# A change to a kernel

A Trainium2 kernel in raw Bass. Each change is traced through the code before it is run; then its result is given, and at the end why.

## The inputs

From the reference program:

~~~python
kernel_name = 'mk_sandwich_d1_jaxref_r4_d12b7d'
~~~

The reference program's inputs, by name, type and shape:

~~~text
L0_attn_query: float32 [8, 1024, 256]
L0_attn_mask: int32 [2, 512]
L0_attn_q_w: float32 [256, 256]
L0_attn_q_b: float32 [256]
L0_attn_k_w: float32 [256, 256]
L0_attn_k_b: float32 [256]
L0_attn_v_w: float32 [256, 256]
L0_attn_v_b: float32 [256]
L0_attn_out_w: float32 [256, 256]
L0_attn_out_b: float32 [256]
L0_ffn_gate_w: float32 [16, 256]
L0_ffn_w_gate: float32 [16, 256, 128]
L0_ffn_w_up: float32 [16, 256, 128]
L0_ffn_w_down: float32 [16, 128, 256]
L0_ffn_sw_gate: float32 [256, 128]
L0_ffn_sw_up: float32 [256, 128]
L0_ffn_sw_down: float32 [128, 256]
~~~

## The kernel

This version passes the check below. Parts that the changes do not touch are left out, as marked.

~~~python
import concourse.bass as bass
from concourse import mybir
from contextlib import ExitStack
BATCHES, SEQ, D = 8, 1024, 256
HEADS = 16
DH = D // HEADS
CH = 128
CHUNKS = SEQ // CH
HALF = SEQ // 2
HC = HALF // CH
KD = D // 128
QUADS = HEADS // 4
STEPS = 2 * QUADS
UNITS = STEPS * CHUNKS
RING = 3
VW = 2 * DH
EXPERTS, HID, TOPK = 16, 128, 8
ALL_E = EXPERTS + 1
TOKENS = BATCHES * SEQ
GROUP = 512
GROUPS = TOKENS // GROUP
EPS = 1e-5
RSQRT_SEED = 0x5F3759DF
RECIP_SEED = 0x7EF311C7
# ... lines 25 to 27 left out
ALU = mybir.AluOpType
ACT = mybir.ActivationFunctionType
AX_X = mybir.AxisListType.X
PARTS = [(0, 0), (1, 0), (0, 1)]
JOBS = {
    23: ("XT", 1, 0, None), 24: ("XT", 1, 1, None), 27: ("XT", 1, 2, None), 28: ("XT", 1, 3, None),
}
for _s in range(STEPS):
    JOBS[8 * _s + 1] = ("SH", 0, _s + 1, None)
for _kind, _off, _i, _at in (
        ("OP", -1, 0, (5, 6, 7, 8)), ("OP", -1, 2, (15, 16, 20, 21)),
        ("QK", 1, 0, (29, 30, 31, 32, 35, 36, 37, 38)), ("V", 1, 0, (39, 40, 43, 44, 45, 46, 47, 48)),
        ("QK", 1, 4, (51, 52, 53, 54, 55, 56, 59, 60))):
    for _n, _u in enumerate(_at):
        JOBS[_u] = (_kind, _off, _i + _n // 2, _n % 2)
X_STATS = {0: 0, 2: 1, 5: 2, 6: 3, 7: 4, 8: 5, 9: 6, 10: 7}
A_STATS = {14: (0, 0), 15: (0, 1), 17: (0, 2), 20: (0, 3), 30: (1, 0), 32: (1, 1), 36: (1, 2), 38: (1, 3)}
SPLITS = {39: (0, 0, 0), 46: (0, 1, 0), 3: (-1, 0, 1), 11: (-1, 1, 1)}
RECIPS = {27: (0, 0, 0), 35: (0, 1, 0), 59: (0, 0, 1), 4: (-1, 1, 1)}
SEEDS = {16: "x", 21: "a0", 40: "a1"}
FIRST_JOBS = [("XT", i) for i in range(4)] + [("QK", i) for i in range(8)]
PER_BATCH = {"XT": 4, "QK": 8, "V": 4, "SH": 8, "OP": 4}
def skipped(job, first, last):
    kind, off, i, part = job
    return off == -1 and first or off == 1 and last or last and kind == "SH" and i == STEPS
def wait_apart(engine, semaphore, value, passed):
    engine.wait_ge(semaphore, value)
    engine.sem_inc(passed, 1)
def both_stages(nc, x, x1, wq, wk, wv, wo, biases, ob, ident_dram, out, comb_dram, gate_w, w_gate, w_up, w_down,
# ... lines 57 to 60 left out
    GC = GROUP // CH
    WC = 3 * D
    ctx = ExitStack()
    with ctx:
        def sb(name, shape, dt=F32):
            return ctx.enter_context(nc.sbuf_tensor(name, shape, dt))
        def sem(name):
            return ctx.enter_context(nc.semaphore(name))
        ident = sb("ident", [128, 128])
        def region():
            return nc.sbuf_base
# ... lines 72 to 92 left out
        def projected(B, m):
            return first_parts if isinstance(B, int) and B == 0 and m == 1 else qk_parts
        def half_of(B, i, w):
            half, n = i // 2 % 2, i % 2
            return projected(B, i // 4)[:, 2 * n + w, half * HALF:(half + 1) * HALF]
        q_stack = [[qk_stack[q][:, p, 0, :] for p in range(2)] for q in range(QUADS)]
        k_stack = [[qk_stack[q][:, p, 1, :] for p in range(2)] for q in range(QUADS)]
# ... lines 100 to 123 left out
        with ExitStack() as banks:
            def pb(name, shape):
                return banks.enter_context(nc.psum_tensor(name, shape, F32))
# ... lines 127 to 130 left out
        with ExitStack() as banks:
            y_bank = banks.enter_context(nc.psum_tensor("y_bank", [128, GC, D], F32))
            u_last = banks.enter_context(nc.psum_tensor("u_bank1", [128, GROUP], F32))
            g_bank = [banks.enter_context(nc.psum_tensor(f"g_bank{i}", [128, GROUP], F32)) for i in range(2)]
            u_bank = [banks.enter_context(nc.psum_tensor("u_bank0", [128, GROUP], F32)), u_last]
# ... lines 136 to 172 left out
        job_read = {k: sem(f"{k}_read") for k in PER_BATCH}
        job_hi = {k: sem(f"{k}_hi") for k in ("XT", "QK")}
        seed_order = [("x", 0), ("x", 1)]
        for B in range(BATCHES):
            seed_order += ([("x", B + 2)] if B + 2 < BATCHES else []) + [("a0", B), ("a1", B)]
        def seed_no(chain, B):
            return seed_order.index((chain, B))
        def nth(kind, B, i):
            return B * PER_BATCH[kind] + (i + 1)
        GATHER_INC = 16 * 2 * 4
        def split_no(B, f, k):
            return 4 * B + 2 * k + f
        STACK_INC = 16 * (4 * 3 + 2)
        def over(place, used, name, shape, dt=F32):
            return nc.alloc_sbuf_tensor_at(name, shape, dt, offset=place + used)
        W_BYTES = 4 * ALL_E * WC
# ... lines 189 to 199 left out
        K = 1024
# ... lines 201 to 227 left out
        E = {n: sem(n) for n in names}
# ... lines 229 to 231 left out
        LN = GC + 12
        ROUTE = 1 + 2 * GC + 4
        LAST = BATCHES - 1
        EARLY = 12
        def lg4(part):
            return job_bank[:, 0:GC * 2 * EXPERTS].rearrange("p (c w e) -> p c w e", c=GC, w=2)[:, :, part, :]
        block = ctx.enter_context(nc.Block())
        @block.sync
        def _(sp):
# ... lines 241 to 247 left out
            def load_x(B):
                wait_apart(sp, job_ready["XT"], nth("XT", B - 1, 3), passed["sp"])
                sp.dma_start(x_in[:, :, :], xv[:, bass.ds(B * CHUNKS, CHUNKS), :]).then_inc(x_loaded, 16)
            def load_stack(B, q, first):
                m = q // 2
                sp.wait_ge(job_read["QK"], nth("QK", B, 4 * m + 3))
                if not first:
                    sp.wait_ge(st_ready, 4 * (UNITS * (B - 1) + 16 * (q + 1)))
# ... lines 256 to 264 left out
            def load_shift(B, s):
                q, f = (s // 2) % QUADS, s % 2
                sp.wait_ge(job_read["SH"], nth("SH", B, s))
                for j in range(4):
                    row = 64 * (j % 2) + 32
                    sp.dma_start(q_stack[q][j // 2][row:row + 1, f * HALF:(f + 1) * HALF].bitcast(F32),
                                 shift_row[f][HC * j:HC * (j + 1), :].bitcast(F32)).then_inc(shift_loaded, 16)
            def gather(B, s):
                q, f = s // 2, s % 2
                if q % 2 == 0 and B + q > 0:
                    sp.wait_ge(ctx_split, split_no(B, f, 0) + 1 if q else split_no(B - 1, f, 1) + 1)
                sp.wait_ge(o_stored, STEPS * B + s + 1)
                for j in range(4):
                    to = 64 * (q % 2) + DH * j
                    sp.dma_start(o_part[f][to:to + DH, :], o_sb[32 * j:32 * j + DH, :]).then_inc(gathered, 16)
                    sp.dma_start(sum_part[f][to:to + DH, :], o_sb[32 * j + DH:32 * j + 2 * DH, :]).then_inc(gathered, 16)
            def load_residual(B, f):
                wait_apart(sp, x1_stored, 16 * (2 * B + f + 1), passed["sp"])
                sp.dma_start(x_res[:, :, :], xv[:, bass.ds(B * CHUNKS + f * HC, HC), :]).then_inc(res_loaded, 16)
            def store_x1(B, f):
                wait_apart(sp, x1_ready, 2 * B + f + 2, passed["sp"])
                sp.dma_start(x1v[:, bass.ds(B * CHUNKS + f * HC, HC), :], x_res[:, :, :]).then_inc(x1_stored, 16)
# ... lines 287 to 307 left out
            def f_load_x(g):
                sp.wait_ge(x1_stored, 16 * (g + 2))
                if g == 0:
                    sp.wait_ge(v_copied, QUADS * BATCHES)
                sp.dma_start(fx_in[:, :, :], x1v[:, bass.ds(g * GC, GC), :]).then_inc(E["f_x_loaded"], 16)
            def store_comb(g):
                wait_apart(sp, E["cbT_read"], g + 1, f_passed["sp"])
                sp.dma_start(comb_dram[:, bass.ds(g * GROUP, GROUP)], combT[:, :]).then_inc(E["comb_stored"], 16)
# ... lines 316 to 325 left out
            def load_res(g):
                wait_apart(sp, E["out_stored"], 16 * (g + 1), f_passed["sp"])
                if g == 0:
                    sp.wait_ge(ctx_split, 4 * BATCHES)
                sp.dma_start(fx_res[:, :, :], x1v[:, bass.ds(g * GC, GC), :]).then_inc(E["f_res_loaded"], 16)
            def store_out(g):
                wait_apart(sp, E["out_ready"], g + 2, f_passed["sp"])
                sp.dma_start(outv[:, bass.ds(g * GC, GC), :], fx_res[:, :, :]).then_inc(E["out_stored"], 16)
# ... lines 334 to 415 left out
        def _(pe):
            mm = nc.tensor.matmul
            before = []
            def st(U, s, kc, j, new_step):
                q, f, p, e, tile = s // 2, s % 2, j // 2, j % 2, 4 * U + j
                if new_step is not None:
                    pe.wait_ge(shift_loaded, 64 * (new_step + 1))
                if tile >= RING:
                    pe.wait_ge(exp_done, tile - RING + 1)
                rows = slice(64 * e, 64 * e + 64)
                mm(st_bank[tile % RING][:, :], k_stack[q][p][rows, kc * CH:(kc + 1) * CH],
                   q_stack[q][p][rows, f * HALF:(f + 1) * HALF], start=True, stop=True).then_inc(st_ready, 1)
            def smax(S, s, kc, half, e):
                q, f = s // 2, s % 2
                p, c = kc // HC, kc % HC
                tok = f * HALF + c * CH
                n = 32 * S + 4 * kc + 2 * half + e
                if n >= RING:
                    pe.wait_ge(smax_read, n - RING + 1)
                rows = slice(64 * e, 64 * e + 64)
                mm(sm_bank[n % RING][:, :], q_stack[q][p][rows, tok:tok + CH],
                   k_stack[q][p][rows, half * HALF:(half + 1) * HALF], start=True, stop=True).then_inc(smax_ready, 1)
            def pv(U, S, s, kc):
                q = s // 2
                if kc == 0 and not (isinstance(S, int) and S == 0):
                    pe.wait_ge(o_stored, S)
                pe.wait_ge(exp_done, 4 * U + 4)
                for j in range(4):
                    last = mm(o_bank[32 * j:32 * j + 32, :], v_quad[q][:, kc, VW * j:VW * j + 32],
                              probs[0 if kc % 2 == 0 else 1][:, j, :], start=(kc == 0), stop=(kc == CHUNKS - 1))
                last.then_inc(pv_done, 1)
            def job(kind, B, i, part=None, job_bank=job_bank, banks=1, before=before):
                if part != 1:
                    if len(before) == banks:
                        pe.wait_ge(*before.pop(0))
                    before.append((job_read[kind], nth(kind, B, i)))
                parts = (0, 1) if part is None else (part,)
                if kind == "XT":
                    half, k = i // 2, i % 2
                    pe.wait_ge(x_normed, B * CHUNKS + HC * (half + 1))
                    for c in range(HC):
                        last = nc.tensor.transpose(job_bank[:, c * CH:(c + 1) * CH],
                                                   x_in[:, half * HC + c, k * 128:(k + 1) * 128], ident[:, :])
                elif kind == "QK":
                    m, half, n = i // 4, i // 2 % 2, "qk"[i % 2]
                    if part != 1:
                        pe.wait_ge(job_read["XT"], nth("XT", B, 2 * half + 1))
                    for k in parts:
                        for t, (a, w) in enumerate(PARTS):
                            last = mm(job_bank[:, :], w_parts[n][w][:, k, m * 128:(m + 1) * 128],
                                      xT[a][:, k, half * HALF:(half + 1) * HALF],
                                      start=(k == 0 and t == 0), stop=(k == KD - 1 and t == len(PARTS) - 1))
                elif kind == "V":
                    if part != 1:
                        pe.wait_ge(job_read["XT"], nth("XT", B, 3))
                    steps = [(k, a, w) for k in range(KD) for a, w in PARTS]
                    for c in [2 * i + n for n in parts]:
                        for t, (k, a, w) in enumerate(steps):
                            last = mm(job_bank[:, (c % 2) * D:(c % 2 + 1) * D], xT[a][:, k, c * CH:(c + 1) * CH],
                                      w_parts["v"][w][:, k, :], start=(t == 0), stop=(t == len(steps) - 1))
                elif kind == "SH":
                    pe.wait_ge(row_max_ready, nth("SH", B, i))
                    last = nc.tensor.transpose(job_bank[0:4 * HC, 0:CH], row_max[:, :], ident[:, :])
                else:
                    f, h = i // 2, i % 2
                    if part != 1:
                        pe.wait_ge(ctx_split, split_no(B, f, 1) + 1)
                    steps = [(k, a, w) for k in range(KD) for a, w in PARTS]
                    for c in [2 * h + n for n in parts]:
                        for t, (k, a, w) in enumerate(steps):
                            last = mm(job_bank[:, (c % 2) * D:(c % 2 + 1) * D], cT[f][a][:, k, c * CH:(c + 1) * CH],
                                      w_parts["o"][w][:, k, :], start=(t == 0), stop=(t == len(steps) - 1))
                if part != 0:
                    last.then_inc(job_ready[kind], 1)
            READ = {"XT": "xT_read", "LG": "lg_read", "CB": "cbT_read", "GT": "gT_read"}
            NTH = {"XT": KD, "LG": 1, "CB": 1, "GT": KD}
            def take_bank(kind, g, i):
                if before:
                    pe.wait_ge(*before.pop())
                before.append((E[READ[kind]], NTH[kind] * g + i + 1))
            def xt(g, par, k):
                take_bank("XT", g, k)
                pe.wait_ge(E["f_x_normed"], GC * (g + 1))
                for c in range(GC):
                    last = nc.tensor.transpose(job_bank[:, c * CH:(c + 1) * CH], fx_in[:, c, k * 128:(k + 1) * 128], ident[:, :])
                last.then_inc(E["xT_ready"], 1)
# ... lines 502 to 516 left out
            def cbt(g):
                take_bank("CB", g, 0)
                pe.wait_ge(E["route_chain"], ROUTE * (g + 1))
                for c in range(GC):
                    last = nc.tensor.transpose(job_bank[0:EXPERTS, c * CH:(c + 1) * CH], comb[:, c, :], ident[:, :])
                last.then_inc(E["cbT_ready"], 1)
            def gu(g, par, e, first):
                n = ALL_E * g + e
                if first and e < EARLY:
                    pe.wait_ge(E["w_split"], e + 1)
                elif first:
                    pe.wait_ge(E["w_split_late"], e - EARLY + 1)
                if n == 0:
                    pe.wait_ge(smax_read, 4 * UNITS * BATCHES)
                if n == 1:
                    pe.wait_ge(exp_done, 4 * UNITS * BATCHES)
                if e == 0:
                    pe.wait_ge(E["xT_read"], KD * (g + 1))
                if not (isinstance(n, int) and n < 2):
                    pe.wait_ge(E["gated_done"], n - 1)
                i = (e + par) % 2
                steps = [(k, a, b) for k in range(KD) for a, b in PARTS]
                for bank, col in ((g_bank[i], 0), (u_bank[i], D)):
                    for t, (k, a, b) in enumerate(steps):
                        last = mm(bank[:, :], w_exp[b][:, e, col + k * HID:col + (k + 1) * HID], fxT[par][a][:, k, :],
                                  start=(t == 0), stop=(t == len(steps) - 1))
                last.then_inc(E["gu_ready"], 1)
            def down(g, par, e):
                n = ALL_E * g + e
                pe.wait_ge(E["h_ready"], n + 1)
                if e == 0 and not (isinstance(g, int) and g == 0):
                    pe.wait_ge(E["y_stored"], 2 * g)
                i = (e + par) % 2
                for c in range(GC):
                    for t, (a, b) in enumerate(PARTS):
                        last = mm(y_bank[:, c, :], h[i][a][:, c * CH:(c + 1) * CH], w_exp[b][:, e, 2 * D:3 * D],
                                  start=(e == 0 and t == 0 and c % 2 == 0), stop=(e == ALL_E - 1 and t == 2),
                                  skip_group_check=True)
                last.then_inc(E["down_done"], 1)
            def gate_transposed(k):
                take_bank("GT", 0, k)
                pe.wait_ge(E["gate_ready"], 1)
                nc.tensor.transpose(job_bank[:, 0:EXPERTS], gate_raw[:, k * 128:(k + 1) * 128],
                                    ident[0:EXPERTS, 0:EXPERTS]).then_inc(E["gT_ready"], 1)
            pe.wait_ge(const_loaded, 16 * 8)
            for n, (kind, i) in enumerate(FIRST_JOBS):
                if (kind, i) == ("QK", 0):
                    pe.wait_ge(weights_split, 9)
                job(kind, 0, i, job_bank=first_bank[n % 2], banks=2)
            pe.wait_ge(job_read["QK"], nth("QK", 0, 7))
            before.clear()
            pe.wait_ge(stack_loaded[0], STACK_INC)
            for S in range(2):
                for n in range(4 * CHUNKS):
                    smax(S, S, n // 4, n // 2 % 2, n % 2)
                if S == 0:
                    job("SH", 0, 0)
            for i in range(4):
                job("V", 0, i, job_bank=first_bank[(i + 1) % 2], banks=2)
            before.pop(0)
            for j in range(RING):
                st(0, 0, 0, j, 0)
            def batch(b, first, last):
                for u in range(UNITS):
                    s, kc = u // CHUNKS, u % CHUNKS
                    U, S = UNITS * b + u, STEPS * b + s
                    maxima = s + 2 < STEPS or not last
                    if kc == 0 and s % 2 == 0:
                        if maxima:
                            B2 = b if s < 6 else b + 1
                            pe.wait_ge(stack_loaded[(s // 2 + 1) % QUADS], STACK_INC * (B2 + 1))
                        pe.wait_ge(v_copied, QUADS * b + s // 2 + 1)
                    def maximum(half, e):
                        if maxima:
                            smax(S + 2, (s + 2) % STEPS, kc, half, e)
                    def scores(j):
                        if u + 1 < UNITS:
                            st(U + 1, (u + 1) // CHUNKS, (u + 1) % CHUNKS, j, S + 1 if kc == CHUNKS - 1 else None)
                        elif not last:
                            st(U + 1, 0, 0, j, S + 1)
                    if u == 0 and first:
                        st(U, s, kc, 3, None)
                    scores(0)
                    scores(1)
                    maximum(0, 0)
                    if last and u == UNITS - 1:
                        gu(0, 0, 0, True)
                    pv(U, S, s, kc)
                    maximum(0, 1)
                    scores(2)
                    maximum(1, 0)
                    scores(3)
                    if u in JOBS and not skipped(JOBS[u], first, last):
                        kind, off, i, part = JOBS[u]
                        job(kind, b + off, i, part)
                    maximum(1, 1)
                    if last:
                        if u in (45, 47):
                            gate_transposed((u - 45) // 2)
                        if u in (50, 52):
                            xt(0, 0, (u - 50) // 2)
                        if u == 54:
                            lg(0, 0)
                        if u == 59:
                            cbt(0)
            for b in range(BATCHES):
                batch(b, b == 0, b == BATCHES - 1)
            gu(0, 0, 1, True)
            before_o = [(o_stored, STEPS * BATCHES)]
            def group(g, par, first, last):
                for e in range(ALL_E):
                    if e + 2 < ALL_E:
                        gu(g, par, e + 2, first)
                    elif not last:
                        gu(g + 1, 1 - par, e + 2 - ALL_E, False)
                    if not last and e in (4, 5):
                        xt(g + 1, 1 - par, e - 4)
                    if not last and e == 7:
                        lg(g + 1, 1 - par)
                    if not last and e == 12:
                        cbt(g + 1)
                    if first and e in (3, 6, 10, 11):
                        job("OP", LAST, {3: 0, 6: 1, 10: 2, 11: 3}[e], job_bank=o_bank, before=before_o)
                    down(g, par, e)
            for g in range(GROUPS):
                group(g, g % 2, g == 0, g == GROUPS - 1)
        @block.scalar
        def _(act):
            def job(kind, B, i, job_bank=job_bank):
                act.wait_ge(job_ready[kind], nth(kind, B, i))
                if kind == "XT":
                    half, k = i // 2, i % 2
                    if not (isinstance(B, int) and B == 0):
                        act.wait_ge(job_ready["V"], nth("V", B - 1, 3))
                    nc.scalar.activation(xT[0][:, k, half * HALF:(half + 1) * HALF], job_bank[:, :],
                                         ACT.Identity).then_inc(job_hi["XT"], 1)
                elif kind == "QK":
                    m, n = i // 4, i % 2
                    if B > 0 and i % 4 == 0:
                        for q in ((2, 3) if m == 0 else (0, 1)):
                            act.wait_ge(stack_loaded[q], STACK_INC * (B + m))
                    nc.scalar.activation(half_of(B, i, 0), job_bank[:, :],
                                         ACT.Identity, bias=bias[:, n, m:m + 1]).then_inc(job_hi["QK"], 1)
                elif kind == "V":
                    if i == 0 and not (isinstance(B, int) and B == 0):
                        act.wait_ge(v_copied, QUADS * B)
                    nc.scalar.activation(v_stage[:, 2 * i:2 * i + 2, :, :],
                                         job_bank[:, :].rearrange("p (c h d) -> p c h d", c=2, h=HEADS),
                                         ACT.Copy).then_inc(job_read["V"], 1)
                elif kind == "OP":
                    f, h = i // 2, i % 2
                    if h == 0 and B > 0:
                        act.wait_ge(x1_ready, 2 * B + f)
                    nc.scalar.activation(attn_out[f][:, 2 * h:2 * h + 2, :],
                                         job_bank[:, :].rearrange("p (c d) -> p c d", c=2),
                                         ACT.Copy).then_inc(job_read["OP"], 1)
            act.wait_ge(weights_split, 9)
            act.wait_ge(bias_set, 2)
            for n, (kind, i) in enumerate(FIRST_JOBS):
                job(kind, 0, i, first_bank[n % 2])
            for i in range(4):
                job("V", 0, i, first_bank[(i + 1) % 2])
            def store_o(S):
                act.wait_ge(pv_done, CHUNKS * S)
                if S > 1:
                    act.wait_ge(gathered, GATHER_INC * (S - 1))
                nc.scalar.activation(o_sb[:, :], o_bank[:, :], ACT.Copy).then_inc(o_stored, 1)
            def split_hi(B, f, k):
                act.wait_ge(divided, split_no(B, f, k) + 1)
                if B > 0:
                    act.wait_ge(job_ready["OP"], nth("OP", B - 1, 2 * f + 1))
                nc.scalar.activation(cT[f][0][:, k, :], o_part[f][:, :], ACT.Identity,
                                     bias=bias[:, 2, k:k + 1]).then_inc(ctx_hi, 1)
            a_ = nc.scalar.activation
            def weight_hi(e):
                if e == 0:
                    for q in (2, 3):
                        act.wait_ge(stack_loaded[q], STACK_INC * BATCHES)
                act.wait_ge(w_loaded[e], 48)
                a_(w_exp[0][:, e, :], f_w_raw[:, e, :], ACT.Copy).then_inc(E["w_hi_ready"], 1)
            def xt_hi(g, par, k):
                act.wait_ge(E["xT_ready"], KD * g + k + 1)
                if not (isinstance(g, int) and g < 2):
                    act.wait_ge(E["gu_ready"], ALL_E * (g - 1))
                a_(fxT[par][0][:, k, :], job_bank[:, :], ACT.Identity).then_inc(E["xT_hi_ready"], 1)
# ... lines 702 to 711 left out
            def small_logits(g):
                act.wait_ge(E["lg_ready"], g + 1)
                if g > 0:
                    act.wait_ge(E["lg_summed"], g)
                a_(lg_small[:, :, :], lg4(1), ACT.Copy).then_inc(E["lg_small_read"], 1)
            def tanh(g):
                act.wait_ge(E["lg_read"], g + 1)
                if not (isinstance(g, int) and g == 0):
                    act.wait_ge(E["route_chain"], ROUTE * g)
                a_(scores[:, :, :], logits[:, :, :], ACT.Tanh, scale=0.5).then_inc(E["tanh_ready"], 1)
            def silu(g, par, e):
                n = ALL_E * g + e
                act.wait_ge(E["gu_ready"], n + 1)
                if not (isinstance(n, int) and n < 2):
                    act.wait_ge(E["gated_done"], n - 1)
                i = (e + par) % 2
                a_(gate_act[i][:, :], g_bank[i][:, :], ACT.Silu).then_inc(E["silu_done"], 1)
            def h_hi(g, par, e):
                n = ALL_E * g + e
                if e < EXPERTS:
                    act.wait_ge(E["h_done"], EXPERTS * g + e + 1)
                else:
                    act.wait_ge(E["gated_done"], n + 1)
                if not (isinstance(n, int) and n < 2):
                    act.wait_ge(E["down_done"], n - 1)
                i = (e + par) % 2
                a_(h[i][0][:, :], h32[i][:, :], ACT.Copy).then_inc(E["h_hi_done"], 1)
            def store_y(g):
                act.wait_ge(E["down_done"], ALL_E * (g + 1))
                act.wait_ge(E["out_ready"], g + 1)
                for i in range(2):
                    a_(y[:, 2 * i:2 * i + 2, :], y_bank[:, 2 * i:2 * i + 2, :], ACT.Copy).then_inc(E["y_stored"], 1)
            def gate_squares():
                act.wait_ge(E["f_const_loaded"], 16)
                a_(x_sq[0:EXPERTS, :], gate_raw[:, :], ACT.Square, accum_out=gate_n[:, 0:1]).then_inc(E["gate_sq_ready"], 1)
            def gT_hi(k):
                act.wait_ge(E["gT_ready"], k + 1)
                a_(gT[0][:, k, :], job_bank[:, 0:EXPERTS], ACT.Identity).then_inc(E["gT_hi"], 1)
            def batch(b, first, last):
                for u in range(UNITS):
                    s, kc = u // CHUNKS, u % CHUNKS
                    U, S = UNITS * b + u, STEPS * b + s
                    for j in range(4):
                        act.wait_ge(st_ready, 4 * U + j + 1)
                        if j == 0 and U == 0:
                            act.wait_ge(stack_loaded[2], STACK_INC)
                            act.wait_ge(stack_loaded[3], STACK_INC)
                        if j == 0 and U >= 2:
                            act.wait_ge(pv_done, U - 1)
                        nc.scalar.activation(probs[kc % 2][:, j, :], st_bank[(4 * U + j) % RING][:, :],
                                             ACT.Exp).then_inc(exp_done, 1)
                    if kc == 0 and not (first and s == 0):
                        store_o(S)
                    if u - 1 in JOBS and not skipped(JOBS[u - 1], first, last):
                        kind, off, i, part = JOBS[u - 1]
                        if kind in ("XT", "QK", "V", "OP") and part != 0:
                            job(kind, b + off, i)
                    if u in SPLITS and not (first and SPLITS[u][0]):
                        off, f, k = SPLITS[u]
                        split_hi(b + off, f, k)
                    if last:
                        if u in (21, 23, 25, 27, 29, 31):
                            weight_hi((u - 21) // 2)
                        if u in (37, 38, 40, 41, 42, 43):
                            weight_hi({37: 6, 38: 7, 40: 8, 41: 9, 42: 10, 43: 11}[u])
                        if u == 22:
                            gate_squares()
                        if u in (44, 45, 47, 48):
                            squares(0, {44: 0, 45: 1, 47: 2, 48: 3}[u])
                        if u in (46, 48):
                            gT_hi((u - 46) // 2)
                        if u in (51, 53):
                            xt_hi(0, 0, (u - 51) // 2)
                        if u == 55:
                            small_logits(0)
                        if u == 56:
                            tanh(0)
            for b in range(BATCHES):
                batch(b, b == 0, b == BATCHES - 1)
            store_o(STEPS * BATCHES)
            def group(g, par, first, last):
                for e in range(ALL_E):
                    silu(g, par, e)
                    if e == 1 and not first:
                        store_y(g - 1)
                    if first and 1 <= e <= ALL_E - EARLY:
                        weight_hi(EARLY + e - 1)
                    if first and e in (3, 9):
                        split_hi(LAST, e // 9, 1)
                    if first and e in (5, 8, 12, 13):
                        job("OP", LAST, {5: 0, 8: 1, 12: 2, 13: 3}[e], o_bank)
                    if not last:
                        if e in (5, 6):
                            squares(g + 1, 2 * (e - 5))
                            squares(g + 1, 2 * (e - 5) + 1)
                        if e in (6, 7):
                            xt_hi(g + 1, 1 - par, e - 6)
                        if e == 9:
                            small_logits(g + 1)
                        if e == 11:
                            tanh(g + 1)
                    h_hi(g, par, e)
            for g in range(GROUPS):
                group(g, g % 2, g == 0, g == GROUPS - 1)
            store_y(GROUPS - 1)
        @block.vector
        def _(dve):
            v = nc.vector
            def ln_x_stats(B, c):
                if c == 0:
                    dve.wait_ge(x_loaded, 16 * (B + 1))
                    if B > 0:
                        dve.wait_ge(x_normed, CHUNKS * B)
                v.bn_stats(stats[:, c, :], x_in[:, c, :]).then_inc(stats_x_done, 1)
            def ln_x_aggr(B, c):
                wait_apart(dve, stats_x_done, CHUNKS * B + c + 1, passed["dve"])
                v.bn_aggr(mv_x[:, c, :], stats[:, c, :]).then_inc(mean_x_ready, 1)
            def ln_a_stats(B, f, c):
                wait_apart(dve, op_biased, PER_BATCH["OP"] * B + 2 * f + c // 2 + 1, passed["dve"])
                if B > 0 and c == 0:
                    dve.wait_ge(x1_ready, 2 * B + f)
                v.bn_stats(stats_a[f][:, c, :], attn_out[f][:, c, :]).then_inc(stats_a_done, 1)
            def ln_a_aggr(B, f, c):
                wait_apart(dve, stats_a_done, HC * (2 * B + f) + c + 1, passed["dve"])
                v.bn_aggr(mv_a[f][:, c, :], stats_a[f][:, c, :]).then_inc(mean_a_ready, 1)
            def seed(n, var, mv, dst):
                v.tensor_scalar(var, mv, EPS, None, ALU.add).then_inc(seed_chain, 1)
                dve.wait_ge(seed_chain, 3 * n + 1)
                v.tensor_scalar(dst.bitcast(I32), var.bitcast(I32), 1, None,
                                ALU.logical_shift_right).then_inc(seed_chain, 1)
                dve.wait_ge(seed_chain, 3 * n + 2)
                v.tensor_scalar(dst.bitcast(I32), dst.bitcast(I32), -1, RSQRT_SEED, ALU.mult,
                                ALU.add).then_inc(seed_chain, 1)
            def seed_x(B):
                dve.wait_ge(mean_x_ready, CHUNKS * (B + 1))
                seed(seed_no("x", B), var_x[:, :], mv_x[:, :, 1], rstd_x[:, :])
            def seed_a(B, f):
                dve.wait_ge(mean_a_ready, HC * (2 * B + f + 1))
                seed(seed_no(f"a{f}", B), var_a[f][:, :], mv_a[f][:, :, 1], rstd_a[f][:, :])
            def reduce(S, s, kc, half):
                f = s % 2
                p, c = kc // HC, kc % HC
                for e in range(2):
                    n = 32 * S + 4 * kc + 2 * half + e
                    dve.wait_ge(smax_ready, n + 1)
                    v.reduce_max(score_max[f][:, HC * (2 * p + e) + c, half:half + 1], sm_bank[n % RING][:, :],
                                 AX_X).then_inc(smax_read, 1)
            def combine_maxima(S, f):
                dve.wait_ge(smax_read, 32 * (S + 1))
                if not (isinstance(S, int) and S == 0):
                    dve.wait_ge(job_ready["SH"], S)
                v.tensor_tensor(row_max[:, :], score_max[f][:, :, 0], score_max[f][:, :, 1],
                                ALU.max).then_inc(row_max_ready, 1)
            def job(kind, B, i, job_bank=job_bank):
                if kind in ("XT", "QK"):
                    dve.wait_ge(job_hi[kind], nth(kind, B, i))
                    if kind == "XT":
                        half, k = i // 2, i % 2
                        at = (slice(None), k, slice(half * HALF, (half + 1) * HALF))
                        v.tensor_tensor(xT[1][at], job_bank[:, :], xT[0][at].bitcast(F32),
                                        ALU.subtract).then_inc(job_read[kind], 1)
                    else:
                        m, n = i // 4, i % 2
                        v.scalar_tensor_tensor(half_of(B, i, 1), job_bank[:, :], bias[:, n, m:m + 1],
                                               half_of(B, i, 0).bitcast(F32), ALU.add,
                                               ALU.subtract).then_inc(job_read[kind], 1)
                    return
                if kind in ("V", "OP"):
                    return
                dve.wait_ge(job_ready[kind], nth(kind, B, i))
                if kind == "SH":
                    f = i % 2
                    S = STEPS * B + i
                    if not (isinstance(S, int) and S < 2):
                        dve.wait_ge(shift_loaded, 64 * (S - 1))
                    v.tensor_scalar(shift_row[f][:, :], job_bank[0:4 * HC, 0:CH], -1.0, None,
                                    ALU.mult).then_inc(job_read["SH"], 1)
            def sum_recip(B, f, k):
                dve.wait_ge(gathered, GATHER_INC * (STEPS * B + 4 * k + 2 + f + 1))
                n = split_no(B, f, k)
                if n:
                    dve.wait_ge(divided, n)
                v.tensor_scalar(recip[:, :].bitcast(I32), sum_part[f][:, :].bitcast(I32), -1, RECIP_SEED,
                                ALU.mult, ALU.add).then_inc(recip_begun, 1)
            def split_lo(B, f, k):
                dve.wait_ge(ctx_hi, split_no(B, f, k) + 1)
                v.scalar_tensor_tensor(cT[f][1][:, k, :], o_part[f][:, :], bias[:, 2, k:k + 1],
                                       cT[f][0][:, k, :].bitcast(F32), ALU.add, ALU.subtract).then_inc(ctx_split, 1)
            def weight_lo(e):
                dve.wait_ge(E["w_hi_ready"], e + 1)
                v.tensor_tensor(w_exp[1][:, e, :], f_w_raw[:, e, :], w_exp[0][:, e, :].bitcast(F32),
                                ALU.subtract).then_inc(E["w_split_late"], 1)
            def rsqrt_step(n, dst, var_, source, guard, tmp, chain, base):
# ... lines 905 to 928 left out
            def ln_rstd(g, n):
                if n == 0:
                    dve.wait_ge(E["f_mean_ready"], GC * (g + 1))
                rsqrt_step(n, f_rstd[:, :], f_var[:, :], f_mv[:, :, 1], (EPS, ALU.add), f_newton[:, :],
                           E["ln_chain"], LN * g + GC)
            def norm_step(g, n):
                if n == 0:
                    dve.wait_ge(E["sq_ready"], GC * (g + 1))
                    if not (isinstance(g, int) and g == 0):
                        dve.wait_ge(E["lg_read"], g)
                rsqrt_step(n, rnorm[:, :, 0], n2[:, :], n2[:, :], (1e-24, ALU.max), newton_n[:, :],
                           E["norm_chain"], 12 * g)
            def xt_lo(g, par, k):
                dve.wait_ge(E["xT_hi_ready"], KD * g + k + 1)
                v.tensor_tensor(fxT[par][1][:, k, :], job_bank[:, :], fxT[par][0][:, k, :].bitcast(F32),
                                ALU.subtract).then_inc(E["xT_read"], 1)
            def sum_logits(g):
                dve.wait_ge(E["lg_small_read"], g + 1)
                if g > 0:
                    dve.wait_ge(E["tanh_ready"], g)
                v.tensor_tensor(logits[:, :, :], lg4(0), lg_small[:, :, :], ALU.add).then_inc(E["lg_summed"], 1)
            def scale_logits(g):
                dve.wait_ge(E["norm_chain"], 12 * (g + 1))
                dve.wait_ge(E["lg_summed"], g + 1)
                v.tensor_tensor(logits[:, :, :], logits[:, :, :], rnorm[:, :, :].to_broadcast([128, GC, EXPERTS]),
                                ALU.mult).then_inc(E["lg_read"], 1)
# ... lines 955 to 979 left out
            def cbt_copy(g):
                dve.wait_ge(E["cbT_ready"], g + 1)
                if not (isinstance(g, int) and g == 0):
                    dve.wait_ge(E["comb_stored"], 16 * g)
                v.tensor_copy(combT[:, :], job_bank[0:EXPERTS, :]).then_inc(E["cbT_read"], 1)
# ... lines 985 to 989 left out
                    dve.wait_ge(E["h_ready"], n - 1)
                if e < EXPERTS:
                    v.tensor_tensor(h32[i][:, :], gate_act[i][:, :], u_bank[i][:, :], ALU.mult).then_inc(E["gated_done"], 1)
                    dve.wait_ge(E["gated_done"], n + 1)
                    dve.wait_ge(cb_loaded[e % 4], 16 * (EXPERTS // 4 * g + e // 4 + 1))
                    v.tensor_tensor(h32[i][:, :], h32[i][:, :], cb[e % 4][:, :], ALU.mult).then_inc(E["h_done"], 1)
                else:
                    v.tensor_tensor(h32[i][:, :], gate_act[i][:, :], u_bank[i][:, :], ALU.mult).then_inc(E["gated_done"], 1)
            def h_lo(g, par, e):
                n = ALL_E * g + e
                i = (e + par) % 2
                dve.wait_ge(E["h_hi_done"], n + 1)
                v.tensor_tensor(h[i][1][:, :], h32[i][:, :], h[i][0][:, :].bitcast(F32),
                                ALU.subtract).then_inc(E["h_ready"], 1)
            def y_stats(g, chunks):
                dve.wait_ge(E["y_stored"], 2 * (g + 1))
                for c in chunks:
                    v.bn_stats(stats_y[:, c, :], y[:, c, :]).then_inc(E["y_chain"], 1)
                for c in chunks:
                    wait_apart(dve, E["y_chain"], LN * g + c + 1, f_passed["dve"])
                    v.bn_aggr(mv_y[:, c, :], stats_y[:, c, :]).then_inc(E["y_mean_ready"], 1)
            def y_rstd(g, n):
                if n == 0:
                    dve.wait_ge(E["y_mean_ready"], GC * (g + 1))
                rsqrt_step(n, rstd_y[:, :], var_y[:, :], mv_y[:, :, 1], (EPS, ALU.add), newton_y[:, :],
                           E["y_chain"], LN * g + GC)
            def gate_step(n):
                if n == 0:
                    dve.wait_ge(E["gate_sq_ready"], 1)
                if n < 12:
                    rsqrt_step(n, gate_n[:, 1:2], gate_n[:, 0:1], gate_n[:, 0:1], (1e-24, ALU.max), gate_n[:, 2:3],
                               E["gate_chain"], 0)
                else:
                    dve.wait_ge(E["gate_chain"], 12)
                    v.tensor_scalar(gate_raw[:, :], gate_raw[:, :], gate_n[:, 1:2], None, ALU.mult).then_inc(E["gate_ready"], 1)
            def gT_lo(k):
                dve.wait_ge(E["gT_hi"], k + 1)
                v.tensor_tensor(gT[1][:, k, :], job_bank[:, 0:EXPERTS], gT[0][:, k, :].bitcast(F32),
                                ALU.subtract).then_inc(E["gT_read"], 1)
            def group_0(u):
                if 24 <= u < 28:
                    ln_stats(0, True, (u - 24,))
                if 28 <= u < 32:
                    for n in range(3):
                        ln_rstd(0, 3 * (u - 28) + n)
                if 32 <= u < 36:
                    for n in range(3):
                        gate_step(3 * (u - 32) + n)
                if u == 36:
                    gate_step(12)
                if u in (47, 49):
                    gT_lo((u - 47) // 2)
                if u in (50, 51):
                    for n in range(6):
                        norm_step(0, 6 * (u - 50) + n)
                if u in (52, 54):
                    xt_lo(0, 0, (u - 52) // 2)
                if u == 56:
                    sum_logits(0)
                    scale_logits(0)
                if u == 57:
                    dve.wait_ge(st_ready, 4 * (UNITS * LAST + 48))
                    for n in range(6):
                        route_step(0, n)
                if u == 58:
                    for n in range(6, ROUTE):
                        route_step(0, n)
                if u == 60:
                    cbt_copy(0)
            for c in range(CHUNKS):
                ln_x_stats(0, c)
            for c in range(CHUNKS):
                ln_x_aggr(0, c)
            seed_x(0)
            dve.wait_ge(const_loaded, 16 * 8)
            v.tensor_scalar(scaled[:, :, :], w_raw["q"], DH ** -0.5, None, ALU.mult).then_inc(weights_split, 1)
            v.tensor_scalar(bias[:, 0, :], bias_raw[:, 0, :], DH ** -0.5, None, ALU.mult).then_inc(bias_set, 1)
            v.tensor_copy(bias[:, 1:3, :], bias_raw[:, 1:3, :]).then_inc(bias_set, 1)
            dve.wait_ge(bias_set, 2)
            dve.wait_ge(weights_split, 1)
            raw = {"q": scaled[:, :, :], "k": w_raw["k"], "v": w_raw["v"], "o": w_raw["o"]}
            for n in "qkvo":
                v.tensor_copy(w_parts[n][0][:, :, :], raw[n]).then_inc(weights_split, 1)
            for i, n in enumerate("qkvo"):
                dve.wait_ge(weights_split, 2 + i)
                v.tensor_tensor(w_parts[n][1][:, :, :], raw[n], w_parts[n][0][:, :, :].bitcast(F32),
                                ALU.subtract).then_inc(weights_split, 1)
            for n, (kind, i) in enumerate(FIRST_JOBS):
                job(kind, 0, i, first_bank[n % 2])
            for S in range(2):
                for kc in range(CHUNKS):
                    reduce(S, S, kc, 0)
                    reduce(S, S, kc, 1)
                if S == 0:
                    combine_maxima(0, 0)
                    job("SH", 0, 0)
            def batch(b, first, last):
                for u in range(UNITS):
                    s, kc = u // CHUNKS, u % CHUNKS
                    S = STEPS * b + s
                    maxima = s + 2 < STEPS or not last
                    if kc == 0 and not (last and s == STEPS - 1):
                        combine_maxima(S + 1, (s + 1) % 2)
                    if u - 1 in JOBS and not skipped(JOBS[u - 1], first, last):
                        kind, off, i, part = JOBS[u - 1]
                        if part != 0:
                            job(kind, b + off, i)
                    if maxima:
                        reduce(S + 2, (s + 2) % STEPS, kc, 0)
                    if u in SPLITS and not (first and SPLITS[u][0]):
                        off, f, k = SPLITS[u]
                        split_lo(b + off, f, k)
                    if u in RECIPS and not (first and RECIPS[u][0]):
                        off, f, k = RECIPS[u]
                        sum_recip(b + off, f, k)
                    if not last and u in X_STATS:
                        ln_x_stats(b + 1, X_STATS[u])
                    if not first and u in A_STATS:
                        ln_a_stats(b - 1, *A_STATS[u])
                    if u in SEEDS:
                        if SEEDS[u] == "x":
                            if not last:
                                seed_x(b + 1)
                        elif not first:
                            seed_a(b - 1, int(SEEDS[u][1]))
                    if maxima:
                        reduce(S + 2, (s + 2) % STEPS, kc, 1)
                    if not last and u in X_STATS:
                        ln_x_aggr(b + 1, X_STATS[u])
                    if not first and u in A_STATS:
                        ln_a_aggr(b - 1, *A_STATS[u])
                    if last:
                        group_0(u)
            for b in range(BATCHES):
                batch(b, b == 0, b == BATCHES - 1)
            def group(g, par, first, last):
                for e in range(ALL_E):
                    gate(g, par, e)
                    if first and 1 <= e <= ALL_E - EARLY:
                        weight_lo(EARLY + e - 1)
                    if first:
                        if e in (3, 9):
                            split_lo(LAST, e // 9, 1)
                        if e == 3:
                            sum_recip(LAST, 1, 1)
                        if e in (12, 13):
                            for c in range(2):
                                ln_a_stats(LAST, 0, 2 * (e - 12) + c)
                        if e == 15:
                            for c in range(HC):
                                ln_a_stats(LAST, 1, c)
                        if e in (14, 16):
                            for c in range(HC):
                                ln_a_aggr(LAST, (e - 14) // 2, c)
                            seed_a(LAST, (e - 14) // 2)
                    if not last:
                        if e in (0, 1):
                            ln_stats(g + 1, False, (2 * e, 2 * e + 1))
                        if e in (2, 3):
# ... lines 1149 to 1177 left out
        def _(pool):
            g = nc.gpsimd
            def set_stacks(q):
                g.memset(v_quad[q][:, :, :], 1.0).then_inc(stacks_set, 1)
                for p in range(2):
                    g.memset(q_stack[q][p][:, :].bitcast(F32), 0.0).then_inc(stacks_set, 1)
                    g.memset(k_stack[q][p][:, :].bitcast(F32), 1.0).then_inc(stacks_set, 1)
# ... lines 1185 to 1197 left out
            def norm_x(B):
                rsqrt(seed_no("x", B), rstd_x[:, :], var_x[:, :], newton[:, :])
                for c in range(CHUNKS):
                    g.tensor_scalar(x_in[:, c, :], x_in[:, c, :], mv_x[:, c, 0:1], rstd_x[:, c:c + 1],
                                    ALU.subtract, ALU.mult).then_inc(x_normed, 1)
            def add_bias(B, f):
                for h in range(2):
                    wait_apart(pool, job_read["OP"], nth("OP", B, 2 * f + h), passed["pool"])
                    at = attn_out[f][:, 2 * h:2 * h + 2, :]
                    g.tensor_tensor(at, at, out_bias[:, :, :], ALU.add).then_inc(op_biased, 1)
# ... lines 1208 to 1221 left out
            def copy_v(B, q, first):
                wait_apart(pool, job_read["V"], nth("V", B, 3), passed["pool"])
                if not first:
                    wait_apart(pool, pv_done, UNITS * (B - 1) + 16 * (q + 1), passed["pool"])
                g.tensor_copy(v_quad[q][:, :, :].rearrange("p c (h w) -> p c h w", h=4)[:, :, :, 0:DH],
                              v_stage[:, :, 4 * q:4 * q + 4, :]).then_inc(v_copied, 1)
            def residual(B, f):
                H = 2 * B + f
# ... lines 1230 to 1237 left out
            def weight_lo(e):
                wait_apart(pool, E["w_hi_ready"], e + 1, f_passed["pool"])
                gp.tensor_tensor(w_exp[1][:, e, :], f_w_raw[:, e, :], w_exp[0][:, e, :].bitcast(F32),
                                 ALU.subtract).then_inc(E["w_split"], 1)
            def f_norm_x(g):
                wait_apart(pool, E["ln_chain"], LN * (g + 1), f_passed["pool"])
                for c in range(GC):
                    gp.tensor_scalar(fx_in[:, c, :], fx_in[:, c, :], f_mv[:, c, 0:1], f_rstd[:, c:c + 1],
                                     ALU.subtract, ALU.mult).then_inc(E["f_x_normed"], 1)
            def finish(g):
                wait_apart(pool, E["y_chain"], LN * (g + 1), f_passed["pool"])
                for c in range(GC):
                    gp.tensor_scalar(y[:, c, :], y[:, c, :], mv_y[:, c, 0:1], rstd_y[:, c:c + 1],
                                     ALU.subtract, ALU.mult).then_inc(E["y_normed"], 1)
                wait_apart(pool, E["f_res_loaded"], 16 * (g + 1), f_passed["pool"])
                wait_apart(pool, E["y_normed"], GC * (g + 1), f_passed["pool"])
                gp.tensor_tensor(fx_res[:, :, :], y[:, :, :], fx_res[:, :, :], ALU.add).then_inc(E["out_ready"], 1)
# ... lines 1255 to 1310 left out
ATTENTION = []
def attention_stage(nc, *arguments):
    ATTENTION[:] = arguments
def expert_stage(nc, x1, out, comb_dram, gate_w, w_gate, w_up, w_down, sw_gate, sw_up, sw_down, ident_dram):
    x, x1, wq, wk, wv, wo, biases, ob, ident_dram = ATTENTION
    both_stages(nc, x, x1, wq, wk, wv, wo, biases, ob, ident_dram, out, comb_dram, gate_w, w_gate, w_up, w_down,
                sw_gate, sw_up, sw_down)
def kernel(**inputs):
# ... lines 1319 to 1333 left out
    t = {n: nc.dram_tensor(f"in_{n}", v.shape, mybir.dt.from_np(v.dtype), kind="ExternalInput").ap() for n, v in laid.items()}
    out = nc.dram_tensor("out", (TOKENS, D), F32, kind="ExternalOutput").ap()
    x1 = nc.dram_tensor("x1", (TOKENS, D), F32).ap()
    comb_dram = nc.dram_tensor("comb_dram", (EXPERTS, TOKENS), F32).ap()
# ... lines 1338 to 1343 left out
~~~

## The check

Each version is built for the chip and then run in the instruction-level simulator with its race detector on. The run must end, and the outputs must be finite and agree with the reference within bounds. A version can fail by a data race, a semaphore race, a deadlock, NaN or inf, wrong values, a read of memory that it has not written, or a refusal by the build. The simulator fills memory that was never written with NaN and refuses most reads of bytes that still belong to an earlier tile. The race detector takes semaphore waits and drains, with what follows from them, as order. Queue order serves between TensorE's matmuls and transposes, except in the row-tile case below; on another engine it does not order a compute instruction's write after an earlier compute instruction's read, whatever the distance. It also counts as data races, when nothing orders them, two engines on one PSUM bank and 32-partition quadrant, reads included; two matmuls from different row tiles of one tiling mode into one bank and quadrant; and two Pool instructions in which different Q7 cores both read or both write the same 16 partitions, the cores being counted from each operand's start partition. A wait on an engine's compute instruction covers its earlier compute instructions. Most reads of SBUF or PSUM bytes last written under another tensor's name are refused, padding included.

## Change 1, to the kernel above

~~~diff
--- before.py
+++ after.py
@@ -599,6 +599,9 @@
                     scores(0)
                     scores(1)
                     maximum(0, 0)
+                    if u in JOBS and not skipped(JOBS[u], first, last):
+                        kind, off, i, part = JOBS[u]
+                        job(kind, b + off, i, part)
                     if last and u == UNITS - 1:
                         gu(0, 0, 0, True)
                     pv(U, S, s, kc)
@@ -606,9 +609,6 @@
                     scores(2)
                     maximum(1, 0)
                     scores(3)
-                    if u in JOBS and not skipped(JOBS[u], first, last):
-                        kind, off, i, part = JOBS[u]
-                        job(kind, b + off, i, part)
                     maximum(1, 1)
                     if last:
                         if u in (45, 47):
@@ -760,12 +760,12 @@
                             act.wait_ge(pv_done, U - 1)
                         nc.scalar.activation(probs[kc % 2][:, j, :], st_bank[(4 * U + j) % RING][:, :],
                                              ACT.Exp).then_inc(exp_done, 1)
+                        if j == 1 and u - 1 in JOBS and not skipped(JOBS[u - 1], first, last):
+                            kind, off, i, part = JOBS[u - 1]
+                            if kind in ("XT", "QK", "V", "OP") and part != 0:
+                                job(kind, b + off, i)
                     if kc == 0 and not (first and s == 0):
                         store_o(S)
-                    if u - 1 in JOBS and not skipped(JOBS[u - 1], first, last):
-                        kind, off, i, part = JOBS[u - 1]
-                        if kind in ("XT", "QK", "V", "OP") and part != 0:
-                            job(kind, b + off, i)
                     if u in SPLITS and not (first and SPLITS[u][0]):
                         off, f, k = SPLITS[u]
                         split_hi(b + off, f, k)
@@ -848,10 +848,10 @@
             def seed_a(B, f):
                 dve.wait_ge(mean_a_ready, HC * (2 * B + f + 1))
                 seed(seed_no(f"a{f}", B), var_a[f][:, :], mv_a[f][:, :, 1], rstd_a[f][:, :])
-            def reduce(S, s, kc, half):
+            def reduce(S, s, kc, half, es=(0, 1)):
                 f = s % 2
                 p, c = kc // HC, kc % HC
-                for e in range(2):
+                for e in es:
                     n = 32 * S + 4 * kc + 2 * half + e
                     dve.wait_ge(smax_ready, n + 1)
                     v.reduce_max(score_max[f][:, HC * (2 * p + e) + c, half:half + 1], sm_bank[n % RING][:, :],
@@ -1037,8 +1037,8 @@
                         gate_step(3 * (u - 32) + n)
                 if u == 36:
                     gate_step(12)
-                if u in (47, 49):
-                    gT_lo((u - 47) // 2)
+                if u in (46, 48):
+                    gT_lo((u - 46) // 2)
                 if u in (50, 51):
                     for n in range(6):
                         norm_step(0, 6 * (u - 50) + n)
@@ -1090,12 +1090,14 @@
                     maxima = s + 2 < STEPS or not last
                     if kc == 0 and not (last and s == STEPS - 1):
                         combine_maxima(S + 1, (s + 1) % 2)
-                    if u - 1 in JOBS and not skipped(JOBS[u - 1], first, last):
-                        kind, off, i, part = JOBS[u - 1]
+                    if maxima:
+                        reduce(S + 2, (s + 2) % STEPS, kc, 0, (0,))
+                    if u in JOBS and not skipped(JOBS[u], first, last):
+                        kind, off, i, part = JOBS[u]
                         if part != 0:
                             job(kind, b + off, i)
                     if maxima:
-                        reduce(S + 2, (s + 2) % STEPS, kc, 0)
+                        reduce(S + 2, (s + 2) % STEPS, kc, 0, (1,))
                     if u in SPLITS and not (first and SPLITS[u][0]):
                         off, f, k = SPLITS[u]
                         split_lo(b + off, f, k)
~~~

### Trace

1. Hunks in order.
 - PE `batch`: `job(...)` moves from after `scores(3)` to after `maximum(0, 0)`, ahead of `pv`. It touches job_bank, `before`, job_ready.
 - ACT `batch`: the job for unit u-1 moves from after the four exps to just after exp j == 1, ahead of `store_o`. It touches job_hi, job_read (V, OP), xT, qk parts, v_stage, attn_out.
 - DVE `reduce`: a parameter `es` with default (0, 1).
 - DVE `group_0`: gT_lo moves from units 47, 49 to 46, 48. It touches gT[1], job_bank, gT_read.
 - DVE `batch`: `reduce` half 0 is split in e=0 and e=1, and the job between them is JOBS[u] instead of JOBS[u-1].

2. Basic cycle for a QK job whose part 1 lies in unit u. DVE at u now waits `job_hi`, which ACT gives in unit u+1 after exp 4(U+1)+1. That exp needs st_ready 4(U+1)+2, given by `scores(0)` and `scores(1)` of PE unit u, both ahead of the job. ACT's j == 0 wait at U+1 is `pv_done >= U`, that is pv up to unit U-1, already issued before unit u's job. ACT also finishes exps 4U+2 and 4U+3 first; their tiles come from PE unit u-1. No loop through PE unit u's pv.

3. Does PE stall on DVE while DVE sits in the job? `smax` number n waits smax_read n-2, meaning reduces up to n-3. With n=4k for `maximum(0,0)`: `maximum(0,1)` needs 4k-2, `maximum(1,0)` needs 4k-1, `maximum(1,1)` needs reduce 4k. Reduce 4k is `reduce(..., 0, (0,))`, now issued before the job. That is what the split provides; PE reaches the end of unit u. In unit u+1 `maximum(0,0)` needs 4k+1, the reduce after the job, and ACT u+1 needs nothing of PE u+1 before its job. `scores(1)` of u+1 needs exp 4(U+1)+2, which follows ACT's job; that job needs only job_ready from PE unit u. Closed.

4. Consecutive jobs: XT at 23 and 24. PE 24 waits job_read XT of job 23: DVE 23, after ACT 24 at j == 1, which needs st tiles 96 and 97 of the batch, issued in PE 23. Met. SH at 25 waits job_read of 24 likewise. SH 17 after OP 16, SH 33 after QK 32, SH 41 after V 40, SH 49 after V 48 and SH 57 after QK 56 have the same shape (OP and V released by ACT at j == 1 of the next unit). Pairs such as (29,30) and (47,48) are not cut by another bank user, so accumulation of QK parts stays whole.

5. SH itself: at u=8s+1 PE waits `row_max_ready` for combine_maxima(S+1), issued by DVE at 8s. DVE at 8s+1 issues reduce e=0, then waits job_ready["SH"], which PE gives after `maximum(0,0)`. That maximum needs reduces of the unit before only. DVE's `shift_loaded` wait, 64*(S-1) for the job's own S, was already passed by PE at the end of the step before. A following load_shift waits job_read, so no other increments can meet the wait.

6. Producers ahead of pv. OP at 5 waits ctx_split from DVE 3 (ACT split_hi at 3); OP at 15 from unit 11. XT at 23 waits x_normed, fed by seed_x at DVE 16. V waits XT reads of units 23 to 28. None of the printed waits in these chains asks for pv_done of the current unit; `copy_v` asks pv_done of the batch before.

7. ACT's extra waits are now before exps 2 and 3. For QK i=0 (ACT 31) it waits stack_loaded[2] and [3] for batch b. Could `load_stack(b, 3)` need unit 31's pv? Its printed waits are job_read QK of batch b and st_ready 4*64*b, both past. SP's order is left out. o_stored for step 3 comes only at ACT 32, so in the old code too it could not precede this load. For i=4 (ACT 53) the wait is stacks 0 and 1 of b+1: job_read QK i=3 is given by DVE 38, st_ready by PE unit 30 at the latest. Closed on the printed waits. V's `v_copied` wait and OP's `x1_ready` wait are for earlier batches.

8. DVE work now behind the job: at unit 30 the A_STATS entry (1,0) follows job 30, which needs ACT 31 and stack 3 of batch b. x1_ready for f=1 needs statistics up to 38 anyway, so no load for unit 31 can hang on unit 30 alone. RECIPS 27, 35, 59 follow their jobs and feed split_hi at 39, 46 and the next batch's 3. No return edge.

9. Last batch: PE `gate_transposed(0)` at 45 and (1) at 47. PE 47 waits gT_read 1: DVE 46 does gT_lo(0) after ACT 46's gT_hi(0). PE's SH at 49 takes the bank behind `gT_read` 2. DVE's SH job is now in 49, ahead of group_0(49): is gT_lo(1) stuck behind it? No, `if u in (46, 48)` puts it in unit 48. It waits gT_hi 2 at ACT 48, from PE 47. ACT 48 also does store_o, needing pv up to 47, which PE issued. xt at 50 waits job_read SH from DVE 49. SH at 57 is skipped by `i == STEPS`. Closed.

10. Memory order. job_bank: ACT waits job_ready, DVE waits job_hi (or job_ready for SH, gT_hi for gT), PE waits the stored job_read, so no two engines meet in the bank. xT overwrite: ACT waits job_ready["V"], and earlier QK job_ready waits in its own stream cover the QK readers. score_max: reduce of S+2 writes the half read by combine(S); combine(S+1) has `dve.wait_ge(job_ready["SH"], S)` for its own S, which follows that read through row_max_ready and PE. row_max likewise. cT, attn_out and shift_row keep their waits inside the moved functions.
 The placing of gT is left out; gT_lo still follows gT_hi, which already writes the pair's first member at 46.

11. Python details: `kind, off, i, part` do not clobber j, s, U or S in ACT's loop; `reduce` without `es` in the prologue still does both. PE's unit 63 has no job, so gu(0,0,0) keeps its order. No count or increment changes, and no operand changes shape, engine or memory.

12. Weighing: the riskiest new dependence is DVE unit u on ACT unit u+1; it closes because scores(0), scores(1) and reduce e=0 all precede the job. The second, gT_read against SH at 49, closes by the move to 48. The remaining doubt is SP and Pool order in left-out lines. The forecast is a pass.

Verdict before the run: it passes the check (chance of passing: 87 in 100).

### Result

The version passed the check. It also gave the right result on a Trainium2 chip.

## Why change 1 passed

A near version deadlocked:

~~~text
DeadlockException: Deadlock detected!
simulate(): machine quiescent with 7 timeline(s) still parked — deadlock:
  Core 0: DVE waits for PE, PE waits for DVE.
  Core 0: DVE is stuck at I-36450 (EventSemaphore, just before kernel.py:887): SH_ready (Sem143) is 63 and must be >= 64. PE I-15429 (Matmult, kernel.py:478) would add 1, but comes 1 instruction after I-15428, where PE is stuck.
  Core 0: PE is stuck at I-15428 (EventSemaphore, just before kernel.py:478): gT_read (Sem161) is 1 and must be >= 2. DVE I-36453 (TensorTensor, kernel.py:1027) would add 1, but comes 2 instructions after I-36450, where DVE is stuck.
[cut]
~~~

From that version to this one:

~~~diff
--- before.py
+++ after.py
@@ -1038,6 +1038,6 @@
                 if u == 36:
                     gate_step(12)
-                if u in (47, 49):
-                    gT_lo((u - 47) // 2)
+                if u in (46, 48):
+                    gT_lo((u - 46) // 2)
                 if u in (50, 51):
                     for n in range(6):
~~~

The rule comes from the code: PE issues in order, and its SH job at unit 49 waits for whoever last read job_bank. In the last batch that reader is DVE's `gT_lo(1)`, which reads what `gate_transposed(1)` wrote at unit 47, so `before` holds `gT_read >= 2`. Change 1 makes DVE run JOBS[u] in its own unit. DVE at 49 therefore waits `job_ready["SH"]` for `nth("SH", 7, 7)` = 64 before it reaches `group_0(49)`.

`if u in (46, 48)` keeps this right. `gT_lo(1)` is queued in DVE unit 48, ahead of that wait. It needs `gT_hi` 2, given by ACT at 48 from PE's transpose at 47. ACT's `store_o` there needs pv only through unit 47.

With `(47, 49)` the near version put `gT_lo(1)` behind the SH job. Its message names the loop. DVE I-36450 needs SH_ready 64 at 63, PE is stuck one instruction before the Matmult that would add 1, and gT_read stands at 1 because I-36453 comes two after I-36450. In the starting kernel the same `(47, 49)` was safe, since DVE took JOBS[u - 1] and so met SH 49 in unit 50.

The other moved waits close too. `scores(0)`, `scores(1)` and the e=0 reduce precede the job, so ACT reaches exp j == 1 and PE reaches the end of its unit.

The trace in hindsight. Step 9 decided it: it asked whether `gT_lo(1)` sits behind SH at 49 and closed that with `if u in (46, 48)`, the line the near version lacks. Steps 2 and 3 close the ring between PE, ACT and DVE, and their indices recount correctly.

Step 8 is false in "RECIPS 27, 35, 59 follow their jobs". Units 35 and 59 hold part 0 of a QK job, and `part != 0` makes DVE skip them; only 27 has a DVE job before its recip. The conclusion stands.

Steps 7 and 10 rested partly on left-out lines, the SP and Pool order and the placing of gT; the pass settles those for the simulated run.

To carry over. When an in-order engine takes a job's wait one unit earlier, list what the producer waits for before that job (here the last reader of the shared bank), and check that the consumer issues it ahead of the moved wait, in the last batch's extra work too.
